# A change to a kernel

A Trainium2 kernel in raw Bass. Each change is traced through the code before it is run; then its result is given, and at the end why.

## The inputs

From the reference program:

~~~python
kernel_name = 'mk_xattn_ffn_d1_seqx_r4_7d3f17'
~~~

The reference program's inputs, by name, type and shape:

~~~text
x: float32 [2, 512, 1024]
ctx_4096: float32 [2, 1024, 1024]
L0_xattn_Wq: float32 [1024, 4096]
L0_xattn_Wk: float32 [1024, 1024]
L0_xattn_Wv: float32 [1024, 1024]
L0_xattn_Wo: float32 [4096, 1024]
L0_xattn_q_norm_w: float32 [128]
L0_xattn_k_norm_w: float32 [128]
L0_ffn_A: float32 [64, 16, 1024]
L0_ffn_B: float32 [64, 1024, 16]
L0_ffn_Wr: float32 [64, 1024]
~~~

## The kernel

This version passes the check below. Parts that the changes do not touch are left out, as marked.

~~~python
import concourse.bass as bass
from concourse import mybir
from contextlib import ExitStack
F32 = mybir.dt.float32
F32R = mybir.dt.float32r
ACT = mybir.ActivationFunctionType
ALU = mybir.AluOpType
AX = mybir.AxisListType
P = 128
NB = 2
SQ = 512
SC = 1024
SK = SC + SQ
D = 1024
# ... lines 15 to 19 left out
QT = SQ // P
KT = SK // P
CW = 512
# ... lines 23 to 33 left out
def projections(nc, x, ctx_t, w_kvq, q_norm, k_norm, ident, xt, arena_a, arena_b, loads, s_st, kd_s, v_s, q_s):
# ... lines 35 to 37 left out
    PIECE = DC * CTX_PIECE
# ... lines 39 to 52 left out
    with ExitStack() as ctx:
        def sb(name, shape, dt=F32):
            return ctx.enter_context(nc.sbuf_tensor(name, shape, dt))
        def sem(name):
            return ctx.enter_context(nc.semaphore(name))
        kvc_hi = arena_a[:, :].rearrange("p (j t) -> p j t", j=DC)
        kvc_lo = arena_b[:, :].rearrange("p (j t) -> p j t", j=DC)
        kvx_hi = sb("kvx_hi", [P, DC, SQ], F32R)
        kvx_lo = sb("kvx_lo", [P, DC, SQ], F32R)
        w_hi = sb("w_hi", [P, 2, DC, CW], F32R)
        w_lo = sb("w_lo", [P, 2, DC, CW], F32R)
        stage = sb("stage_a", [P, 2, PIECE])
# ... lines 65 to 134 left out
        def _(sp):
            def load(item, free, src):
                sp.wait_ge(s_lo, free)
                sp.dma_start(stage[:, item % 2, :].rearrange("p (j n) -> p j n", j=src.shape[1]),
                             src).then_inc(s_stage[item % 2], 16)
            with sp.Fori(0, NB) as b:
                ctx_b = ctx_t[bass.ds(b, 1), :, :].rearrange("o (j p) t -> p (o j) t", p=P)
                for i, (kind, ci, p) in enumerate(head_items):
# ... lines 143 to 147 left out
                    if i == SHARED - 1:
                        for t in range(2):
                            sp.wait_ge(s_xtr, b * 2 * QT + 2 * QT)
                            sp.dma_start(xt[:, t, :], x[bass.ds(b * SQ + t * P, P), :]).then_inc(s_x[t], 16)
                    if i == 5:
                        for t in range(2, QT):
                            sp.wait_ge(s_xtr, b * 2 * QT + 2 * QT + 2 * (t - 1))
                            sp.dma_start(xt[:, t % 2, :], x[bass.ds(b * SQ + t * P, P), :]).then_inc(s_x[t % 2], 16)
# ... lines 156 to 164 left out
            loads.key(sp, 0, 0)
            for n in range(GRP):
                loads.query(sp, 0, n)
            loads.value(sp, 0, 0)
        @block.gpsimd
        def _(pool):
            pool.sem_inc(s_lo, ITEMS)
            nc.gpsimd.memset(ident[:, :], 0.0).then_inc(s_id, 1)
            pool.wait_ge(s_id, 1)
            nc.gpsimd.affine_select(out=ident[:, :], in_=ident[:, :], compare_op=ALU.not_equal, fill=1.0, base=0,
                                    pattern=[[-1, P]], channel_multiplier=1).then_inc(s_id, 1)
            def split(item, ready, done, free, hi, lo):
                raw = stage[:, item % 2, :].rearrange("p (j n) -> p j n", j=hi.shape[1])
                pool.wait_ge(s_stage[item % 2], ready)
                pool.wait_ge(s_unit, free)
                pool.sem_inc(s_carry, 1)
# ... lines 181 to 212 left out
        def _(pe):
            pe.sem_inc(s_unit, UNITS)
            pe.sem_inc(s_xtr, 2 * QT)
            pe.sem_inc(s_tr, NORMS)
            pe.wait_ge(s_id, 2)
            def product(u, wbuf, t, rest_ready=None):
                hi, lo, cols = tokens(t)
                for j in range(DC):
                    if rest_ready is not None and j == WROWS:
                        pe.wait_ge(s_lo, rest_ready)
                    if rest_ready is not None and j in (0, WROWS, WROWS + WROWS // 2):
                        pe.wait_ge(s_flo, {0: 3, WROWS: 5, WROWS + WROWS // 2: 6}[j])
                    if rest_ready is not None and j == DC // 2:
# ... lines 226 to 229 left out
            def transposes(m, free):
                pe.wait_ge(s_elo, free)
                for h in range(HPC):
                    last = nc.tensor.transpose(ps_t[:, m % 2, h * P:(h + 1) * P],
                                               kn[:, source(m), h * P:(h + 1) * P], ident[:, :])
                last.then_inc(s_tr, 1)
            with pe.Fori(0, NB) as b:
                for u, (kind, ci, t) in enumerate(PLAN):
# ... lines 238 to 250 left out
                    if u in SPREAD_AT:
                        tt = SPREAD_AT[u]
                        for e in range(2):
# ... lines 254 to 256 left out
                            for j in range(HPC):
                                last = nc.tensor.transpose(
                                    ps_x[:, e, j * P:(j + 1) * P],
                                    xt[:, tt % 2, (e * HPC + j) * P:(e * HPC + j + 1) * P], ident[:, :])
# ... lines 261 to 292 left out
        def _(act):
            act.sem_inc(s_elo, OUTS)
            act.dma_start(wn[:, 0:1], q_norm.rearrange("(p a) -> p a", a=1)).then_inc(s_w, 16)
            act.dma_start(wn[:, 1:2], k_norm.rearrange("(p a) -> p a", a=1)).then_inc(s_w, 16)
            for i, item in enumerate(head_items[:SHARED]):
                hi, lo = split_target(*item)
                raw = stage[:, i % 2, :].rearrange("p (j n) -> p j n", j=hi.shape[1])
                act.wait_ge(s_stage[i % 2], 16 * (i // 2 + 1))
                for rows in halves(hi):
                    nc.scalar.activation(hi[:, rows, :], raw[:, rows, :], ACT.Copy).then_inc(s_fhi, 1)
            act.wait_ge(s_fhi, 2 * SHARED)
            act.sem_inc(s_hi, SHARED)
# ... lines 305 to 307 left out
            nc.scalar.activation(wqs[:, 0:1], wqs[:, 1:2], ACT.Copy, scale=wn[:, 1:2]).then_inc(s_wqs, 1)
# ... lines 309 to 316 left out
            def key_hi(m, ready, stored):
                act.wait_ge(s_tr, ready)
                act.wait_ge(s_st[m % 2], stored)
                nc.scalar.activation(e_hi[:, m % 2, :], ps_t[:, m % 2, :], ACT.Copy).then_inc(s_ehi, 1)
            def query_hi(m, ready, stored):
                act.wait_ge(s_tr, ready)
                act.wait_ge(s_st[m % 2], stored)
                nc.scalar.activation(e_hi[:, m % 2, :], ps_t[:, m % 2, :], ACT.Copy, scale=wqs[:, 0:1])\
# ... lines 325 to 335 left out
            with act.Fori(0, NB) as b:
                for u, (kind, ci, t) in enumerate(PLAN):
# ... lines 338 to 346 left out
                    if kind == "v":
# ... lines 348 to 350 left out
                        nc.scalar.activation(e_hi[:, u % 2, :], ps_u[:, u % 4, :], ACT.Copy).then_inc(s_ehi, 1)
# ... lines 352 to 354 left out
                    if u in SPREAD_AT:
                        tt = SPREAD_AT[u]
                        for e in range(2):
                            act.wait_ge(s_xtr, b * 2 * QT + 2 * QT + 2 * tt + e + 1)
                            nc.scalar.activation(
                                kvx_hi[:, e * HPC:(e + 1) * HPC, tt * P:(tt + 1) * P],
                                ps_x[:, e, :].rearrange("p (j t) -> p j t", j=HPC), ACT.Copy).then_inc(s_xhi, 1)
# ... lines 362 to 386 left out
                dst_hi, dst_lo = (q[HEADS - HPC:HEADS, bass.ds(b, 1), :, SQ - P:SQ].rearrange("h o d t -> d (h o) t")
# ... lines 388 to 390 left out
        def _(dve):
            dve.sem_inc(s_kn, NORMS)
            dve.sem_inc(s_ssum, NORMS)
            dve.sem_inc(s_xlo, 2 * QT)
            for s in range(2):
                dve.sem_inc(s_st[s], 32)
            for i, item in enumerate(head_items[:SHARED]):
                hi, lo = split_target(*item)
                raw = stage[:, i % 2, :].rearrange("p (j n) -> p j n", j=hi.shape[1])
# ... lines 400 to 404 left out
                dve.sem_inc(s_lo, 1)
# ... lines 406 to 413 left out
            def normed(u, m, slot, nth, tr_free):
                dve.wait_ge(s_sqrt, nth)
                nc.vector.reciprocal(ss[:, m % 2, 2, :], ss[:, m % 2, 1, :]).then_inc(s_rs, 1)
                dve.wait_ge(s_rs, nth)
                dve.wait_ge(s_tr, tr_free)
                nc.vector.tensor_tensor(kn[:, slot, :].rearrange("p (h d) -> p h d", h=HPC),
                                        ps_u[:, u % 4, :].rearrange("p (h d) -> p h d", h=HPC),
                                        ss[:, m % 2, 2, :].rearrange("p (h a) -> p h a", a=1).to_broadcast([P, HPC, DH]),
# ... lines 422 to 432 left out
            with dve.Fori(0, NB) as b:
                link = 0
                for u, (kind, ci, t) in enumerate(PLAN):
# ... lines 436 to 458 left out
                    if u in NORM_AT:
# ... lines 460 to 466 left out
                        dve.sem_inc(s_carry, 1)
# ... lines 468 to 473 left out
                        nc.vector.reciprocal(ln_r[:, tt % 2, 1:2], ln_r[:, tt % 2, 0:1]).then_inc(s_dv, 1)
# ... lines 475 to 491 left out
class TokenNorm:
    NE = D // CW
    def __init__(self, nc, ctx, acc, y, ident):
        def sem(name):
            return ctx.enter_context(nc.semaphore(name))
        self.nc, self.acc, self.ident = nc, acc, ident
        self.y_hi = y[:, 0:DC * SQ].rearrange("p (j t) -> p j t", j=DC)
        self.y_lo = y[:, DC * SQ:2 * DC * SQ].rearrange("p (j t) -> p j t", j=DC)
# ... lines 500 to 509 left out
    def norm_vector(self, dve, t, yn):
        nc, st, mv, r = self.nc, self.st, self.mv, self.r
        for e in range(self.NE):
            ins = nc.vector.bn_stats(st[:, e, :], self.acc[:, t, e * CW:(e + 1) * CW])
# ... lines 514 to 519 left out
        nc.vector.reciprocal(r[:, 1:2], r[:, 0:1]).then_inc(self.s_link, 1)
# ... lines 521 to 523 left out
        nc.vector.tensor_scalar(yn[:, t % 2, 0:D], self.acc[:, t, :], mv[:, 0:1], r[:, 1:2],
# ... lines 525 to 529 left out
    def spread_tensor(self, pe, t, yn, banks):
        pe.wait_ge(self.s_yn, t + 1)
        for e in range(self.NE):
            if t:
                pe.wait_ge(self.s_xlo, self.NE * (t - 1) + e + 1)
            for j in range(HPC):
                c = e * HPC + j
                last = self.nc.tensor.transpose(banks[:, e, j * P:(j + 1) * P], yn[:, t % 2, c * P:(c + 1) * P],
                                                self.ident[:, :])
            last.then_inc(self.s_xtr, 1)
    def spread_scalar(self, act, t, banks):
        n = t % QT
        for e in range(self.NE):
            act.wait_ge(self.s_xtr, self.NE * t + e + 1)
            self.nc.scalar.activation(self.y_hi[:, e * HPC:(e + 1) * HPC, n * P:(n + 1) * P],
                                      banks[:, e, :].rearrange("p (j t) -> p j t", j=HPC), ACT.Copy)\
                .then_inc(self.s_xhi, 1)
    def spread_vector(self, dve, t, banks):
        n = t % QT
        for e in range(self.NE):
            dve.wait_ge(self.s_xhi, self.NE * t + e + 1)
            rows, cols = slice(e * HPC, (e + 1) * HPC), slice(n * P, (n + 1) * P)
            self.nc.vector.tensor_tensor(self.y_lo[:, rows, cols],
                                         banks[:, e, :].rearrange("p (j t) -> p j t", j=HPC),
                                         self.y_hi[:, rows, cols].bitcast(F32), ALU.subtract).then_inc(self.s_xlo, 1)
class Loads:
    def __init__(self, nc, ctx, arena_a, arena_b, kd_s, v_s, q_s):
        def sem(name):
            return ctx.enter_context(nc.semaphore(name))
        n_kd = NB * SK
        self.k_hi = arena_a[:, 0:n_kd].rearrange("p (b t) -> p b t", b=NB)
        self.k_lo = arena_a[:, n_kd:2 * n_kd].rearrange("p (b t) -> p b t", b=NB)
        self.q_hi = arena_a[:, 2 * n_kd:].rearrange("p (n t) -> p n t", n=GRP)
        self.v_hi = arena_b[:, 0:n_kd].rearrange("p (b t d) -> p b t d", b=NB, t=KT)
        self.v_lo = arena_b[:, n_kd:2 * n_kd].rearrange("p (b t d) -> p b t d", b=NB, t=KT)
        self.q_lo = arena_b[:, 2 * n_kd:].rearrange("p (n t) -> p n t", n=GRP)
        self.kd_s, self.v_s, self.q_s = kd_s, v_s, q_s
        self.s_k = [sem("l_k0"), sem("l_k1")]
        self.s_v = [sem("l_v0"), sem("l_v1")]
        self.s_q = [sem(f"l_q{n}") for n in range(GRP)]
    def key(self, eng, g, b):
        for dst, src in zip((self.k_hi, self.k_lo), self.kd_s):
            eng.dma_start(dst[:, b, :].bitcast(F32), src[bass.ds(g, 1), b, :, :].rearrange("o d t -> d (o t)"))\
                .then_inc(self.s_k[b], 16)
    def value(self, eng, g, b):
        for dst, src in zip((self.v_hi, self.v_lo), self.v_s):
            eng.dma_start(dst[:, b, :, :].rearrange("p t d -> p (t d)").bitcast(F32),
                          src[bass.ds(g, 1), b, :, :, :].rearrange("o p t d -> p (o t d)")).then_inc(self.s_v[b], 16)
    def query(self, eng, g, n):
        for dst, src in zip((self.q_hi, self.q_lo), self.q_s):
# ... lines 580 to 586 stand in the diff
    SB = 4
    BLK = 4
    LAG_M = 12
# ... lines 590 to 596 stand in the diff
    N_WO = QT * (D // CW)
    WHALF = D // 2
    with ExitStack() as ctx:
        def sb(name, shape, dt=F32):
            return ctx.enter_context(nc.sbuf_tensor(name, shape, dt))
        def sem(name):
            return ctx.enter_context(nc.semaphore(name))
        k_hi, k_lo, q_hi, q_lo, v_hi, v_lo = loads.k_hi, loads.k_lo, loads.q_hi, loads.q_lo, loads.v_hi, loads.v_lo
        wo_hi = sb("wo_hi", [P, GRP, D], F32R)
        wo_lo = sb("wo_lo", [P, GRP, D], F32R)
        pr = sb("pr", [P, 2, 1 + BLK, SQ])
        pt_hi = sb("pt_hi", [P, 4, SQ], F32R)
        pt_lo = sb("pt_lo", [P, 3, SQ], F32R)
        o_hi = sb("o_hi", [P, GRP, SQ], F32R)
        o_lo = sb("o_lo", [P, GRP, SQ], F32R)
        oraw = hgw[:, 1, :]
        on = sb("on", [P, SQ])
        rb = sb("rb", [P, SQ])
        diag = sb("diag", [P, QT, P], F32R)
        ones = sb("ones", [P, P], F32R)
# ... lines 617 to 625 stand in the diff
        ps_s = ctx.enter_context(nc.psum_tensor("ps_s", [P, SB, CW], F32))
        ps_x = ctx.enter_context(nc.psum_tensor("ps_mx", [P, 2, CW], F32))
        ps_o = ctx.enter_context(nc.psum_tensor("ps_o", [P, SQ], F32))
        ps_m = ctx.enter_context(nc.psum_tensor("ps_m", [P, CW], F32))
        s_acc = sem("b_acc")
        s_carry = sem("b_carry")
        s_ones = sem("b_ones")
        s_whi = sem("b_whi")
        s_wlo = sem("b_wlo")
        s_wst = [sem("b_wst0"), sem("b_wst1")]
        s_mx = sem("b_mx")
        s_max = sem("b_max")
        s_nm = sem("b_nm")
        s_diag = sem("b_diag")
        s_score = sem("b_score")
        s_exp = sem("b_exp")
        s_plo = sem("b_plo")
        s_pv = sem("b_pv")
        s_blk = sem("b_blk")
# ... lines 645 to 656 stand in the diff
        s_olo = sem("b_olo")
        s_wo = sem("b_wo")
        s_add = sem("b_add")
        block = ctx.enter_context(nc.Block())
        def exists(k, y):
            return not (isinstance(k, int) and (k == 0 and y < 0 or k == KVH and y >= 0))
        def tiles(k, y):
            return k * BODY + (BODY + y + 1)
        def heads(k, n):
            return k * HB + (HB + n + 1)
        def blocks(k, m):
            return k * (3 * HB) + (3 * HB + m + 1)
        def units(k, v):
            return k * (NB * N_WO) + (NB * N_WO + v + 1)
        def at(k, s, lag):
            y = s - lag
            return y // KT if y % KT == 0 and exists(k, y) else None
        WO_SLOTS = {}
        for b in range(NB):
            for u in range(N_WO):
                raw = ((b + 1) * GRP - 1) * KT + LAG_WO + u
                WO_SLOTS[raw % BODY] = (raw // BODY, b, u)
        def wo_unit(k, s):
            if s not in WO_SLOTS:
                return None
            back, b, u = WO_SLOTS[s]
            if isinstance(k, int) and (k == 0 and back or k == KVH and not back):
                return None
            return (b * N_WO + u) - back * NB * N_WO, b, u
        def pieces_before(s):
            done = [(0 if back else 1, t, (b * N_WO + u) - back * NB * N_WO)
                    for t, (back, b, u) in WO_SLOTS.items() if t < s]
            return max(done)[2] if done else max(b * N_WO + u for back, b, u in WO_SLOTS.values() if not back) - NB * N_WO
        def sums_before(k, s):
            n = (s - LAG_SUM) // KT
            return min(n, -1) if last_units(k) else n
        LAST = max(s for s, (back, b, u) in WO_SLOTS.items() if back)
        W0 = LAST - N_WO + 1
        NORM_AT = {W0 - 14: 0, W0 - 12: 1, W0 - 10: 2, W0 - 8: 3}
        SPREAD_AT = {W0 - 13: 0, W0 - 11: 1, W0 - 9: 2, W0 - 7: 3}
        def last_units(k):
            return isinstance(k, int) and k == KVH
        def alternate(k, b):
            return last_units(k) and b == NB - 1
        def wo_bank(k, b, u):
            return ps_o[:, :] if alternate(k, b) and u % 2 else ps_m[:, :]
        def slots(k):
            return range(LAST + 1 if last_units(k) else BODY)
        def w_piece(s):
            i, off = divmod(s - 54, 4)
            return (i // 2, i % 2) if off == 0 and 0 <= i < 2 * GRP else None
        def stores_done(eng):
            for sem, count in stores:
# ... lines 710 to 719 stand in the diff
                    if exists(k, s):
                        n = s // KT
                        if s % KT == 0 and not (first and n < GRP):
                            sp.wait_ge(s_score, tiles(k, (n - GRP + 1) * KT - 1))
                            loads.query(sp, k, n)
                        if s == 1 and not first:
                            sp.wait_ge(s_score, tiles(k, GRP * KT - 1 - BODY))
                            loads.key(sp, k, 0)
                        if s == 2 and not first:
                            sp.wait_ge(s_pv, tiles(k, GRP * KT - 1 - BODY))
                            loads.value(sp, k, 0)
                        if s == LAG_S + 1:
                            sp.wait_ge(s_score, tiles(k, -1))
                            loads.key(sp, k, 1)
                        if s == LAG_V + 2:
                            sp.wait_ge(s_pv, tiles(k, -1))
                            loads.value(sp, k, 1)
                        if s in (51, 55, 63, 71):
                            h = (51, 55, 63, 71).index(s)
# ... lines 739 to 758 stand in the diff
            with sp.Fori(1, KVH) as k:
                run(k)
            run(KVH)
            sp.dma_start(hgw[:, 0, :].rearrange("p (j n) -> p j n", j=DC),
                         wr_t.rearrange("(j p) n -> p j n", p=P)).then_inc(s_wr, 16)
        @block.gpsimd
        def _(pool):
            pool.sem_inc(s_wlo, 2 * GRP)
            pool.sem_inc(s_plo, BODY)
            pool.sem_inc(s_on, HB)
            stores_done(pool)
            nc.gpsimd.memset(ones[:, :].bitcast(F32), 1.0).then_inc(s_ones, 1)
            def run(k):
                for s in slots(k):
                    y = s - LAG_S
                    if exists(k, y):
                        pool.wait_ge(s_exp, tiles(k, y))
                        pool.wait_ge(s_pv, tiles(k, y - 3))
                        nc.gpsimd.tensor_tensor(pt_lo[:, y % 3, :], pr[:, y // BLK % 2, 1 + y % BLK, :],
                                                pt_hi[:, y % 4, :].bitcast(F32), ALU.subtract).then_inc(s_plo, 1)
# ... lines 779 to 785 stand in the diff
                        h, half = w_piece(s)
                        i = 2 * h + half
                        cols = slice(half * WHALF, (half + 1) * WHALF)
                        pool.wait_ge(s_wst[h % 2], k * 32 + 16 * (h // 2 + 1))
                        pool.wait_ge(s_wo, units(k, -1))
                        pool.sem_inc(s_carry, 1)
                        nc.gpsimd.tensor_scalar(wo_hi[:, h, cols], stage[:, h % 2, cols], 1.0, 1.0, ALU.mult, ALU.mult)\
                            .then_inc(s_whi, 1)
                        pool.wait_ge(s_whi, k * (2 * GRP) + (i + 1))
                        nc.gpsimd.tensor_tensor(wo_lo[:, h, cols], stage[:, h % 2, cols],
                                                wo_hi[:, h, cols].bitcast(F32), ALU.subtract).then_inc(s_wlo, 1)
            run(0)
            with pool.Fori(1, KVH) as k:
                run(k)
            run(KVH)
        @block.tensor
        def _(pe):
            pe.sem_inc(s_mx, BODY)
            pe.sem_inc(s_score, BODY)
            pe.sem_inc(s_pv, BODY)
            pe.sem_inc(s_sum, HB)
            pe.sem_inc(s_wo, NB * N_WO)
            pe.wait_ge(s_ones, 1)
            def run(k):
                for s in slots(k):
# ... lines 811 to 817 stand in the diff
                    y = s - LAG_S
                    if exists(k, y):
                        n, j = y // KT, y % KT
                        bank = ps_s[:, j % SB, :]
                        pe.wait_ge(s_exp, tiles(k, y - SB))
                        if j == 0:
                            pe.wait_ge(s_diag, heads(k, n))
                        if j < SB:
                            nc.tensor.matmul(bank, ones[:, :], diag[:, :, :].rearrange("p i q -> p (i q)"),
                                             start=True, stop=False, skip_group_check=True)
                        b, r, ks = n % HB // GRP, n % GRP, slice(j * P, (j + 1) * P)
                        nc.tensor.matmul(bank, k_hi[:, b, ks], q_hi[:, r, :], start=False, stop=False,
                                         skip_group_check=True)
                        nc.tensor.matmul(bank, k_hi[:, b, ks], q_lo[:, r, :], start=False, stop=False,
                                         skip_group_check=True)
                        nc.tensor.matmul(bank, k_lo[:, b, ks], q_hi[:, r, :], start=False, stop=True,
                                         skip_group_check=True).then_inc(s_score, 1)
                    y = s - LAG_M
                    if exists(k, y):
                        n, e = y // KT, y % KT
                        i, c = 2 * (e // 6) + e % 2, e % 6 // 2
                        b, r = n % HB // GRP, n % GRP
                        if e == 0:
                            pe.wait_ge(loads.s_q[r], k * 64 + 32 * (n // GRP + 1))
                            if r == 0:
                                pe.wait_ge(loads.s_k[b], k * 32 + 32)
                        pe.wait_ge(s_max, tiles(k, y - 2))
                        nc.tensor.matmul(ps_x[:, i % 2, :], q_hi[:, r, i * P:(i + 1) * P],
                                         k_hi[:, b, c * CW:(c + 1) * CW], start=c == 0, stop=True,
                                         skip_group_check=True).then_inc(s_mx, 1)
                    y = s - LAG_V
                    if exists(k, y):
                        n, j = y // KT, y % KT
                        b = n % HB // GRP
                        if y % (GRP * KT) == 0:
                            pe.wait_ge(loads.s_v[b], k * 32 + (32 if y >= 0 else 0))
                        if j == 0:
                            pe.wait_ge(s_oraw, heads(k, n - 1))
                        pe.wait_ge(s_plo, tiles(k, y))
                        split_matmul(nc, ps_o[:, :], v_hi[:, b, j, :], v_lo[:, b, j, :],
                                     pt_hi[:, y % 4, :], pt_lo[:, y % 3, :], j == 0, j == KT - 1).then_inc(s_pv, 1)
                    if wo_unit(k, s):
                        v, b, u = wo_unit(k, s)
                        last_head = v // N_WO * GRP + GRP - 1
                        if u == 0:
                            pe.wait_ge(s_olo, heads(k, last_head))
                            if b == 0:
                                pe.wait_ge(s_wlo, k * (2 * GRP) + (4 * GRP if v >= 0 else 2 * GRP))
                        if alternate(k, b) and u == 1:
# ... lines 867 to 873 stand in the diff
                                                wo_hi[:, h, ws], wo_lo[:, h, ws], h == 0, h == GRP - 1)
                        last.then_inc(s_wo, 1)
                    if last_units(k) and s in SPREAD_AT:
                        norm.spread_tensor(pe, SPREAD_AT[s], stage, ps_x)
            run(0)
            with pe.Fori(1, KVH) as k:
                run(k)
            run(KVH)
        @block.scalar
# ... lines 883 to 889 stand in the diff
                for s in slots(k):
                    n = at(k, s, LAG_V + KT)
                    if n is not None:
                        act.wait_ge(s_pv, tiles(k, n * KT + KT - 1))
                        act.wait_ge(s_on, heads(k, n - 1))
                        nc.scalar.activation(oraw, ps_o[:, :], ACT.Copy).then_inc(s_oraw, 1)
                    y = s - LAG_S
                    if exists(k, y):
                        j = y % KT
                        act.wait_ge(s_score, tiles(k, y))
                        act.wait_ge(s_plo, tiles(k, y - 2 * BLK))
                        act.wait_ge(s_blk, blocks(k, y // BLK - 2))
                        nc.scalar.activation(pr[:, y // BLK % 2, 1 + y % BLK, :], ps_s[:, j % SB, :], ACT.Exp)
                        act.wait_ge(s_pv, tiles(k, y - 4))
                        nc.scalar.activation(pt_hi[:, y % 4, :], ps_s[:, j % SB, :], ACT.Exp).then_inc(s_exp, 1)
                    n = at(k, s, LAG_S + 14)
                    if n is not None:
# ... lines 907 to 917 stand in the diff
                        if h == 0:
                            act.wait_ge(s_wo, units(k, n // GRP * N_WO - 1))
                        act.wait_ge(s_on, heads(k, n))
                        nc.scalar.activation(o_hi[:, h, :], on[:, :], ACT.Copy).then_inc(s_ohi, 1)
                    if last_units(k) and s in NORM_AT:
                        norm.norm_scalar(act, NORM_AT[s])
                    if last_units(k) and s in SPREAD_AT:
                        norm.spread_scalar(act, SPREAD_AT[s], ps_x)
            run(0)
            with act.Fori(1, KVH) as k:
                run(k)
            run(KVH)
        @block.vector
        def _(dve):
            dve.sem_inc(s_max, BODY)
            dve.sem_inc(s_blk, 3 * HB)
            dve.sem_inc(s_rshi, HB)
            dve.sem_inc(s_rslo, HB)
            dve.sem_inc(s_ri, HB)
            dve.sem_inc(s_olo, HB)
            dve.sem_inc(s_add, NB * N_WO)
            dve.sem_inc(s_nm, HB)
            dve.sem_inc(s_diag, HB)
            dve.sem_inc(s_ohi, HB)
            stores_done(dve)
            def run(k):
                for s in slots(k):
                    y = s - LAG_S - 1
                    if exists(k, y) and y % BLK == BLK - 1:
                        m = y // BLK
                        here, nth = m % 2, m % 3
                        dve.wait_ge(s_exp, tiles(k, y))
                        dve.wait_ge(s_blk, blocks(k, m - 1))
                        if nth == 2:
                            dve.wait_ge(s_rslo, heads(k, m // 3 - 1))
                        dst = rsum[:, :] if nth == 2 else pr[:, 1 - here, 0, :]
                        terms = pr[:, here, (0 if nth else 1):, :].rearrange("p n q -> p q n")
                        nc.vector.tensor_reduce(dst, terms, AX.X, ALU.add).then_inc(s_blk, 1)
                    n = at(k, s, LAG_S + 15)
                    if n is not None:
                        dve.wait_ge(s_rshi, heads(k, n))
                        nc.vector.tensor_tensor(rs_lo[:, :], rsum[:, :], rs_hi[:, :].bitcast(F32), ALU.subtract)\
# ... lines 960 to 968 stand in the diff
                        dve.wait_ge(s_ohi, heads(k, n))
                        nc.vector.tensor_tensor(o_lo[:, h, :], on[:, :], o_hi[:, h, :].bitcast(F32), ALU.subtract)\
                            .then_inc(s_olo, 1)
                    y = s - LAG_M
                    if exists(k, y):
                        n, e = y // KT, y % KT
                        i, c = 2 * (e // 6) + e % 2, e % 6 // 2
                        dve.wait_ge(s_mx, tiles(k, y))
                        nc.vector.reduce_max(mx[:, n % 2, i, c:c + 1], ps_x[:, i % 2, :], AX.X).then_inc(s_max, 1)
                        if e == KT - 1:
                            dve.wait_ge(s_max, tiles(k, y))
                            nc.vector.tensor_reduce(nm[:, n % 2, :], mx[:, n % 2, :, :], AX.X, ALU.max, negate=True)\
                                .then_inc(s_nm, 1)
                            dve.wait_ge(s_nm, heads(k, n))
                            dve.wait_ge(s_score, tiles(k, (n - 1) * KT + SB - 1))
                            nc.vector.tensor_tensor(
                                diag[:, :, :], ident[:, :].rearrange("p (a q) -> p a q", a=1).to_broadcast([P, QT, P]),
                                nm[:, n % 2, :].rearrange("p (i a) -> p i a", a=1).to_broadcast([P, QT, P]),
                                ALU.mult).then_inc(s_diag, 1)
                    if wo_unit(k, s):
                        v, b, u = wo_unit(k, s)
                        if isinstance(k, int) and k == 0 and u == 0:
                            dve.wait_ge(s_acc, 16)
                        dve.wait_ge(s_wo, units(k, v))
                        part = acc[:, b * QT + u // 2, u % 2 * CW:(u % 2 + 1) * CW]
                        nc.vector.tensor_tensor(part, part, wo_bank(k, b, u), ALU.add).then_inc(s_add, 1)
                    if last_units(k) and s in NORM_AT:
                        if NORM_AT[s] == 0:
                            dve.wait_ge(s_wlo, KVH * (2 * GRP) + 2 * GRP)
                            dve.wait_ge(s_add, units(k, -N_WO - 1))
                        norm.norm_vector(dve, NORM_AT[s], stage)
                    if last_units(k) and s in SPREAD_AT:
                        norm.spread_vector(dve, SPREAD_AT[s], ps_x)
            run(0)
            with dve.Fori(1, KVH) as k:
                run(k)
            run(KVH)
def experts(nc, a_t, b_r, acc, ident, stage, hgw, arena_b, norm, s_wr, out):
    TOP = 8
    TAKEN = -3.0e38
    MC = KR // P
    RC = P // EXPERTS
    NE = D // CW
    NV = QT * NE
    with ExitStack() as ctx:
        def sb(name, shape, dt=F32):
            return ctx.enter_context(nc.sbuf_tensor(name, shape, dt))
        def sem(name):
            return ctx.enter_context(nc.semaphore(name))
        y_hi, y_lo = norm.y_hi, norm.y_lo
        wr_raw = hgw[:, 0, :].rearrange("p (j n) -> p j n", j=DC)
        h_hi = arena_b[:, 0:MC * SQ].rearrange("p (m t) -> p m t", m=MC)
        h_lo = arena_b[:, MC * SQ:].rearrange("p (m t) -> p m t", m=MC)
        b_hi = sb("b_hi", [P, MC, D], F32R)
# ... lines 1023 to 1028 left out
        gx = sb("gx", [P, SQ])
        hg = hgw
# ... lines 1031 to 1035 left out
        ps_h = ctx.enter_context(nc.psum_tensor("ps_h", [P, 2, SQ], F32))
        ps_y = ctx.enter_context(nc.psum_tensor("ps_y", [P, 2, CW], F32))
        ps_g = ctx.enter_context(nc.psum_tensor("ps_g", [P, SQ], F32))
# ... lines 1039 to 1072 left out
        def _(sp):
            a_view = a_t.rearrange("(j p) n -> p j n", p=P)
            for i, (b, m) in enumerate(ITEMS):
                if i >= 2:
                    sp.wait_ge(s_lo, i - 1)
                sp.dma_start(stage[:, i % 2, :].rearrange("p (j n) -> p j n", j=DC),
# ... lines 1079 to 1085 left out
        def _(pool):
            for i, (b, m) in enumerate(ITEMS):
                pool.wait_ge(s_stage[i % 2], 16 * (i // 2 + 1))
                raw = stage[:, i % 2, :]
# ... lines 1090 to 1096 left out
        def _(pe):
            for kind, b, n in STEPS:
                if kind == "t":
                    norm.spread_tensor(pe, b * QT + n, yn, ps_x)
                elif kind == "r":
                    if b == 0:
                        pe.wait_ge(s_wrlo, 1)
                    pe.wait_ge(norm.s_xlo, NE * QT * (b + 1))
# ... lines 1105 to 1110 left out
                elif kind == "s":
# ... lines 1112 to 1114 left out
                    for i in range(QT):
                        last = nc.tensor.transpose(ps_r[:, i, :], gx[0:EXPERTS, i * P:(i + 1) * P],
                                                   ident[0:EXPERTS, 0:EXPERTS])
                    last.then_inc(s_rtr, 1)
                elif kind == "h":
# ... lines 1120 to 1125 left out
                    for j in range(DC):
                        if n == 1 and j == DC - 2:
                            pe.wait_ge(s_gate, RC * (b + 1))
                            for i in range(QT):
                                last = nc.tensor.transpose(ps_g[:, i * P:(i + 1) * P], gates[:, i, :], ident[:, :])
# ... lines 1131 to 1149 left out
        def _(act):
            act.wait_ge(s_wr, 16)
            nc.scalar.activation(wr_hi[:, :, :], wr_raw, ACT.Copy).then_inc(s_wrhi, 1)
            for kind, b, n in STEPS:
                t = b * QT + n
                if kind == "n":
                    norm.norm_scalar(act, t)
                elif kind == "t":
                    if b == 1 and n == 0:
                        act.wait_ge(s_h, MC)
                    norm.spread_scalar(act, t, ps_x)
                elif kind == "r":
# ... lines 1162 to 1164 left out
                    nc.scalar.activation(gx[0:EXPERTS, :], ps_g[0:EXPERTS, :], ACT.Copy).then_inc(s_sc, 1)
# ... lines 1166 to 1170 left out
                elif kind == "h":
                    if n > 0:
                        m = n - 1
                        q = b * MC + m
                        if m == 0:
# ... lines 1176 to 1178 left out
                            nc.scalar.activation(gx[:, :], ps_g[:, :], ACT.Copy).then_inc(s_gx, 1)
# ... lines 1180 to 1182 left out
                        nc.scalar.activation(h_hi[:, m, :], hg[:, m % 2, :], ACT.Copy).then_inc(s_hhi, 1)
                        if b == 0:
                            act.wait_ge(s_b[m % 2], 16 * (m // 2 + 1))
                            nc.scalar.activation(b_hi[:, m, :], yn[:, m % 2, :], ACT.Copy)\
                                .then_inc(s_bhi, 1)
                elif kind == "y":
                    q = b * NV + n
                    act.wait_ge(s_ot, q + 1)
                    act.dma_start(out[(b * QT + n // NE) * P:(b * QT + n // NE + 1) * P,
                                      n % NE * CW:(n % NE + 1) * CW],
                                  acc[:, b * QT + n // NE, n % NE * CW:(n % NE + 1) * CW]).then_inc(s_out, 16)
            act.wait_ge(s_out, 16 * NB * NV)
        @block.vector
        def _(dve):
# ... lines 1197 to 1204 left out
            for kind, b, n in STEPS:
                t = b * QT + n
                if kind == "n":
                    if t == QT:
                        dve.wait_ge(s_blo, MC)
                    norm.norm_vector(dve, t, yn)
                elif kind == "t":
                    norm.spread_vector(dve, t, ps_x)
                elif kind == "s":
# ... lines 1214 to 1235 left out
                    link(nc.vector.reciprocal(row[:, 2, :], row[:, 1, :]))
                    link(nc.vector.tensor_scalar(row[:, 3, :], row[:, 2, :], GATE_SCALE, None, ALU.mult))
                    for r in range(RC):
                        nc.vector.tensor_tensor(gates[:, :, r * EXPERTS:(r + 1) * EXPERTS], z[:, 1, :, :],
                                                row[:, 3, :].rearrange("p (t a) -> p t a", a=1)
                                                .to_broadcast([P, QT, EXPERTS]), ALU.mult).then_inc(s_gate, 1)
                elif kind == "h":
                    if n > 0:
                        m = n - 1
                        q = b * MC + m
                        dve.wait_ge(s_h, q + 1)
                        dve.wait_ge(s_gx, b + 1)
                        if q >= 2:
                            dve.wait_ge(s_hlo, q - 1)
                        nc.vector.tensor_tensor(hg[:, m % 2, :], ps_h[:, m % 2, :], gx[:, :], ALU.mult)\
                            .then_inc(s_hg, 1)
                        dve.wait_ge(s_hhi, q + 1)
                        nc.vector.tensor_tensor(h_lo[:, m, :], hg[:, m % 2, :], h_hi[:, m, :].bitcast(F32),
                                                ALU.subtract).then_inc(s_hlo, 1)
                        if b == 0:
                            dve.wait_ge(s_bhi, m + 1)
                            nc.vector.tensor_tensor(b_lo[:, m, :], yn[:, m % 2, :],
                                                    b_hi[:, m, :].bitcast(F32), ALU.subtract).then_inc(s_blo, 1)
                elif kind == "y":
                    q = b * NV + n
                    dve.wait_ge(s_y, q + 1)
                    part = acc[:, b * QT + n // NE, n % NE * CW:(n % NE + 1) * CW]
                    nc.vector.tensor_tensor(part, part, ps_y[:, n % 2, :], ALU.add).then_inc(s_ot, 1)
def cross_attention_and_experts(nc, x, ctx_t, w_kvq, q_norm, k_norm, wo, a_t, b_r, wr_t, out):
    x_rows = x.rearrange("b s d -> (b s) d")
    out_rows = out.rearrange("b s d -> (b s) d")
# ... lines 1267 to 1274 stand in the diff
        arena_b = outer.enter_context(nc.sbuf_tensor("arena_b", [P, DC * SC], F32R))
        stage = outer.enter_context(nc.sbuf_tensor("stage", [P, 2, D], F32))
        s_st = [outer.enter_context(nc.semaphore(n)) for n in ("a_st0", "a_st1")]
        loads = Loads(nc, outer, arena_a, arena_b, kd_s, v_s, q_s)
        stores = projections(nc, x_rows, ctx_t, w_kvq, q_norm, k_norm, ident, stage, arena_a, arena_b, loads, s_st,
                             kd_s, v_s, q_s)
        with ExitStack() as ctx:
            acc = ctx.enter_context(nc.sbuf_tensor("acc", [P, NB * QT, D], F32))
# ... lines 1283 to 1289 stand in the diff
    import concourse.bacc as bacc
    from concourse.bass_utils import run_bass_kernel_spmd as run
    nc = bacc.Bacc("TRN2", target_bir_lowering=False, num_devices=1)
    g = {k: np.asarray(v) for k, v in inputs.items()}
    arrays = {
        "in_x": np.ascontiguousarray(g["x"]),
        "in_ctx_t": np.ascontiguousarray(g["ctx_4096"].transpose(0, 2, 1)),
        "in_w_kvq": np.concatenate([g["L0_xattn_Wk"], g["L0_xattn_Wv"], g["L0_xattn_Wq"]], axis=1),
        "in_q_norm": g["L0_xattn_q_norm_w"],
        "in_k_norm": g["L0_xattn_k_norm_w"],
        "in_wo": g["L0_xattn_Wo"],
        "in_a_t": np.ascontiguousarray(g["L0_ffn_A"].transpose(2, 1, 0).reshape(D, KR)),
        "in_b_r": np.ascontiguousarray(g["L0_ffn_B"].transpose(2, 0, 1).reshape(KR, D)),
        "in_wr_t": np.ascontiguousarray(g["L0_ffn_Wr"].T),
    }
    ins = [nc.dram_tensor(n, a.shape, F32, kind="ExternalInput").ap() for n, a in arrays.items()]
    out = nc.dram_tensor("out_0", (NB, SQ, D), F32, kind="ExternalOutput").ap()
    cross_attention_and_experts(nc, *ins, out)
    r = run(nc, [arrays], core_ids=[0])
    return r.results[0]["out_0"]
~~~

## The check

Each version is built for the chip and then run in the instruction-level simulator with its race detector on. The run must end, and the outputs must be finite and agree with the reference within bounds. A version can fail by a data race, a semaphore race, a deadlock, NaN or inf, wrong values, a read of memory that it has not written, or a refusal by the build. The simulator fills memory that was never written with NaN and refuses most reads of bytes that still belong to an earlier tile.

## Change 1, to the kernel above

~~~diff
--- before.py
+++ after.py
@@ -580,7 +580,7 @@
             eng.dma_start(dst[:, n % GRP, :].bitcast(F32),
                           src[bass.ds(g * GRP + n % GRP, 1), n // GRP, :, :].rearrange("o d t -> d (o t)"))\
                 .then_inc(self.s_q[n % GRP], 16)
-def attention(nc, stores, loads, wo, x, wr_t, acc, ident, stage, hgw, l_s, r_s, norm, s_wr):
+def attention(nc, stores, loads, wo, x, wr_t, acc, ident, stage, hgw, norm, s_wr):
     NBLK = SK // CW
     HB = NB * GRP
     BODY = HB * KT
@@ -590,7 +590,7 @@
     LAG_S = LAG_M + 15
     LAG_V = LAG_S + 3
     LAG_SUM = LAG_S + 16
-    LAG_RI = LAG_S + 21
+    LAG_RI = LAG_S + 16
     LAG_ON = LAG_S + 25
     LAG_OLO = LAG_S + 27
     LAG_WO = LAG_S + 28
@@ -617,9 +617,6 @@
         rsum = sb("rsum", [P, SQ])
         rs_hi = sb("rs_hi", [P, SQ], F32R)
         rs_lo = sb("rs_lo", [P, SQ], F32R)
-        lrow = sb("lrow", [1, SQ])
-        lq = sb("lq", [P, QT])
-        ri = sb("ri", [P, QT])
         mx = sb("mx", [P, 2, QT, NBLK])
         nm = sb("nm", [P, 2, QT])
         first_exp = sb("first_exp", [P, 1])
@@ -645,12 +642,7 @@
         s_rshi = sem("b_rshi")
         s_rslo = sem("b_rslo")
         s_sum = sem("b_sum")
-        s_lrow = sem("b_lrow")
-        s_d1 = sem("b_d1")
-        s_lq = sem("b_lq")
         s_ri = sem("b_ri")
-        s_d2 = sem("b_d2")
-        s_rb = sem("b_rb")
         s_oraw = sem("b_oraw")
         s_on = sem("b_on")
         s_ohi = sem("b_ohi")
@@ -710,10 +702,6 @@
                 eng.wait_ge(sem, count)
         @block.sync
         def _(sp):
-            sp.sem_inc(s_d1, 16 * HB)
-            sp.sem_inc(s_d2, 16 * HB)
-            sp.sem_inc(s_lq, 16 * HB)
-            sp.sem_inc(s_rb, 16 * HB)
             def run(k):
                 for s in slots(k):
                     first = isinstance(k, int) and k == 0
@@ -739,20 +727,6 @@
                             sp.wait_ge(s_wlo, k * (2 * GRP) + (2 * GRP + 2 * (h - 1)))
                             sp.dma_start(stage[:, h % 2, :], wo[bass.ds(k * (GRP * DH) + h * DH, DH), :])\
                                 .then_inc(s_wst[h % 2], 16)
-                    n = at(k, s, LAG_SUM + 1)
-                    if n is not None:
-                        sp.wait_ge(s_lrow, heads(k, n))
-                        sp.dma_start(l_s[:, :], lrow[:, :]).then_inc(s_d1, 16)
-                        sp.wait_ge(s_d1, 16 * heads(k, n))
-                        sp.dma_start(lq[:, :], l_s.rearrange("o (p e) -> (o p) e", e=QT)).then_inc(s_lq, 16)
-                    n = at(k, s, LAG_RI)
-                    if n is not None:
-                        sp.wait_ge(s_ri, heads(k, n))
-                        sp.wait_ge(s_rb, 16 * heads(k, n - 1))
-                        sp.dma_start(r_s.rearrange("o (p e) -> (o p) e", e=QT), ri[:, :]).then_inc(s_d2, 16)
-                        sp.wait_ge(s_d2, 16 * heads(k, n))
-                        sp.wait_ge(s_on, heads(k, n - 1))
-                        sp.dma_start(rb[:, :], r_s[0:1, :].to_broadcast([P, SQ])).then_inc(s_rb, 16)
             stores_done(sp)
             sp.dma_start(acc[:, :, :], x.rearrange("(t p) d -> p t d", p=P)).then_inc(s_acc, 16)
             run(0)
@@ -779,7 +753,7 @@
                     n = at(k, s, LAG_ON)
                     if n is not None:
                         pool.wait_ge(s_oraw, heads(k, n))
-                        pool.wait_ge(s_rb, 16 * heads(k, n))
+                        pool.wait_ge(s_ri, heads(k, n))
                         pool.wait_ge(s_olo, heads(k, n - 1))
                         nc.gpsimd.tensor_tensor(on[:, :], oraw, rb[:, :], ALU.mult).then_inc(s_on, 1)
                     if w_piece(s) and exists(k, s):
@@ -811,7 +785,7 @@
                     n = at(k, s, LAG_SUM)
                     if n is not None:
                         pe.wait_ge(s_rslo, heads(k, n))
-                        pe.wait_ge(s_lrow, heads(k, n - 1))
+                        pe.wait_ge(s_ri, heads(k, n - 1))
                         pe.wait_ge(s_add, units(k, pieces_before(s)))
                         nc.tensor.matmul(ps_m[:, :], ones[:, :], rs_hi[:, :], start=True, stop=False)
                         nc.tensor.matmul(ps_m[:, :], ones[:, :], rs_lo[:, :], start=False, stop=True).then_inc(s_sum, 1)
@@ -867,7 +841,7 @@
                             pe.wait_ge(s_oraw, heads(k, -1))
                         else:
                             pe.wait_ge(s_add, units(k, v - 1 - (1 if alternate(k, b) and u > 1 else 0)))
-                        pe.wait_ge(s_lrow, heads(k, sums_before(k, s)))
+                        pe.wait_ge(s_ri, heads(k, sums_before(k, s)))
                         qs, ws = slice(u // 2 * P, (u // 2 + 1) * P), slice(u % 2 * CW, (u % 2 + 1) * CW)
                         for h in range(GRP):
                             last = split_matmul(nc, wo_bank(k, b, u), o_hi[:, h, qs], o_lo[:, h, qs],
@@ -883,7 +857,6 @@
         def _(act):
             act.sem_inc(s_exp, BODY)
             act.sem_inc(s_oraw, HB)
-            act.sem_inc(s_lrow, HB)
             stores_done(act)
             nc.scalar.activation(first_exp[:, :], ident[:, 0:1], ACT.Exp)
             def run(k):
@@ -907,11 +880,6 @@
                         act.wait_ge(s_blk, blocks(k, 3 * n + 2))
                         act.wait_ge(s_sum, heads(k, n - 1))
                         nc.scalar.activation(rs_hi[:, :], rsum[:, :], ACT.Copy).then_inc(s_rshi, 1)
-                    n = at(k, s, LAG_SUM)
-                    if n is not None:
-                        act.wait_ge(s_sum, heads(k, n))
-                        act.wait_ge(s_d1, 16 * heads(k, n - 1))
-                        nc.scalar.activation(lrow[:, :], ps_m[0:1, :], ACT.Copy).then_inc(s_lrow, 1)
                     n = at(k, s, LAG_OLO - 1)
                     if n is not None:
                         h = n % GRP
@@ -960,9 +928,12 @@
                             .then_inc(s_rslo, 1)
                     n = at(k, s, LAG_RI)
                     if n is not None:
-                        dve.wait_ge(s_lq, 16 * heads(k, n))
-                        dve.wait_ge(s_d2, 16 * heads(k, n - 1))
-                        nc.vector.reciprocal(ri[:, :], lq[:, :]).then_inc(s_ri, 1)
+                        dve.wait_ge(s_sum, heads(k, n))
+                        dve.wait_ge(s_on, heads(k, n - 1))
+                        nc.vector.reciprocal(rb[:, 0:SQ // 2], ps_m[:, 0:SQ // 2])
+                    n = at(k, s, LAG_RI + 1)
+                    if n is not None:
+                        nc.vector.reciprocal(rb[:, SQ // 2:], ps_m[:, SQ // 2:]).then_inc(s_ri, 1)
                     n = at(k, s, LAG_OLO)
                     if n is not None:
                         h = n % GRP
@@ -1267,8 +1238,6 @@
     kd_s = [nc.dram_tensor(n, (KVH, NB, P, SK), F32, kind="Internal").ap() for n in ("kd_hi_s", "kd_lo_s")]
     v_s = [nc.dram_tensor(n, (KVH, NB, P, KT, DH), F32, kind="Internal").ap() for n in ("v_hi_s", "v_lo_s")]
     q_s = [nc.dram_tensor(n, (HEADS, NB, P, SQ), F32, kind="Internal").ap() for n in ("q_hi_s", "q_lo_s")]
-    l_s = nc.dram_tensor("l_s", (1, SQ), F32, kind="Internal").ap()
-    r_s = nc.dram_tensor("r_s", (1, SQ), F32, kind="Internal").ap()
     with ExitStack() as outer:
         ident = outer.enter_context(nc.sbuf_tensor("ident", [P, P], F32))
         arena_a = outer.enter_context(nc.sbuf_tensor("arena_a", [P, DC * SC], F32R))
@@ -1283,7 +1252,7 @@
             hgw = ctx.enter_context(nc.sbuf_tensor("hgw", [P, 2, SQ], F32))
             norm = TokenNorm(nc, ctx, acc, arena_a, ident)
             s_wr = ctx.enter_context(nc.semaphore("c_wr"))
-            attention(nc, stores, loads, wo, x_rows, wr_t, acc, ident, stage, hgw, l_s, r_s, norm, s_wr)
+            attention(nc, stores, loads, wo, x_rows, wr_t, acc, ident, stage, hgw, norm, s_wr)
             experts(nc, a_t, b_r, acc, ident, stage, hgw, arena_b, norm, s_wr, out_rows)
 def kernel(**inputs):
     import numpy as np
~~~

### Trace

1. The hunks in order.
 - `attention` loses the parameters `l_s, r_s`.
 - `LAG_RI` goes from `LAG_S + 21` to `LAG_S + 16`.
 - The SBUF tensors `lrow`, `lq` and `ri` go.
 - The semaphores `s_lrow`, `s_d1`, `s_lq`, `s_d2` and `s_rb` go; `s_ri` stays.
 - sync: four pre-increments and both DMA round trips go.
 - gpsimd: the multiply into `on` waits on `s_ri` instead of `s_rb`.
 - tensor, sum: `s_lrow` of head n-1 becomes `s_ri` of head n-1.
 - tensor, Wo unit: `s_lrow` of `sums_before(k, s)` becomes `s_ri` with the same index.
 - scalar: the pre-increment of `s_lrow` and the copy from `ps_m` go.
 - vector: two half reciprocals go from `ps_m` to `rb`, at slots `LAG_RI` and `LAG_RI + 1`; only the second increments `s_ri`.
 - The DRAM tensors `l_s` and `r_s` and the call's arguments go.

2. Constants. KT = 1536/128 = 12 and QT = 4. `arena_a` has 8·1024 = 8192 columns per partition. The keys take 2·2·1536 = 6144, which leaves 2048 = GRP·512, so GRP = 4. HB = 8, BODY = 96, N_WO = 4·2 = 8. LAG_M = 12, LAG_S = 27, LAG_SUM = 43, LAG_RI = 43 (it was 48), LAG_ON = 52, LAG_OLO = 54, LAG_WO = 55.

3. Values and operands. The `ones` matmul puts the column sums into all 128 rows of `ps_m`, so the reciprocal of `ps_m` has the layout that the broadcast of `r_s` gave. Columns 0:256 and 256:512 together cover `rb` [P, 512]. VectorE reads fp32 PSUM and writes fp32 SBUF, with one PSUM input, which the Trainium skill's PSUM page allows. This closes.

4. Does gpsimd read the first half of `rb` before it lands? Only the second reciprocal carries `.then_inc(s_ri, 1)`. Both are VectorE instructions; the Trainium skill calls that queue strict FIFO, and its VectorE page says that a next op normally starts only after the pipe empties, while warning that this is no visibility fence for a same-engine read. Here the reader is another engine, gated on the completion of the later instruction, with other Vector work possible in between. The shape is at most a possible hazard, not a certain one.

5. Is `rb` overwritten while gpsimd still reads it? Vector waits `s_on` at `heads(k, n - 1)` before the first half. For k=0, n=0 that is 8, met by the pre-increment `pool.sem_inc(s_on, HB)`. For n=1 it is 9, which comes from the multiply of head 0. The second half follows in program order behind the same wait. Closed by `dve.wait_ge(s_on, heads(k, n - 1))`.

6. Is `ps_m` overwritten by the next sum while it is read? The sum of head n waits `s_ri >= heads(k, n - 1)`, and that increment is the second half's. For k=0, n=0 the value is 8, from `dve.sem_inc(s_ri, HB)`. For n=1 it is 9, raised at vector slot 44, well before tensor slot 55. Closed.

7. Can a sum and its reciprocal block each other? Sum n stands at tensor slot 43+12n and needs `s_rslo` from vector slot 42+12n, and `s_add` for pieces at slots before s. Vector's first half at slot 43+12n needs only `s_sum`. No cycle here.

8. The Wo units also write `ps_m` and wait on `s_ri` at `sums_before(k, s)`. Does a unit share a slot with a sum? `raw = ((b + 1) * GRP - 1) * KT + LAG_WO + u`. For b=0 this is 91..98, so slots 91..95 (back 0) and 0..2 (back 1). For b=1 it is 139..146, so slots 43..50 (back 1). Sums stand at 43+12n modulo 96: 43, 55, 67, 79, 91, 7, 19, 31. Slots 43 and 91 coincide, each with u=0.

9. First pass, k=0. At slot 43 the unit has back 1, so `wo_unit` gives None. At slots 0..2 likewise. The first live unit is slot 91, with b=0, u=0, v=0.

10. Tensor at slot 91. Sum n = (91-43)/12 = 4 runs first: it waits `s_ri >= heads(0, 3)` = 12. That is 8 pre-increments plus heads 0..3, whose second halves stand at vector slots 44, 56, 68 and 80, so it is met. Later in the slot comes the unit. It waits `s_olo >= heads(0, 3)` = 12, raised by vector at slot 54+36 = 90, which is met. It then waits `pe.wait_ge(s_ri, heads(k, sums_before(k, s)))`. `last_units(0)` is false, so `sums_before` is (91-43)//12 = 4, and the value is 0+8+5 = 13.

11. Where does increment 13 come from? From head 4's second reciprocal, at `at(k, s, LAG_RI + 1)`: s - 44 = 48, so slot 92. Apart from the pre-increment, no other line increments `s_ri`, so the count is 12 until vector reaches slot 92.

12. What does vector have to pass in slot 91? The first half waits `s_sum` for head 4, which step 10's sum raises, and `s_on` of head 3. Then, still in slot 91, `if wo_unit(k, s):` applies with v=0, and `dve.wait_ge(s_wo, units(k, v))` wants 0+16+1 = 17. `s_wo` starts at 16 by `pe.sem_inc(s_wo, NB * N_WO)`; the 17th is `last.then_inc(s_wo, 1)` of the very unit that stands behind `s_ri >= 13`.

13. Could the tensor wait be skipped? It stands outside the `if`/`else` on `alternate`, so every unit meets it. Could vector reach slot 92 first? Its stream is in order, with the wait ahead of the reciprocal. Tensor waits on vector's slot 92, and vector waits on tensor's slot 91. Before the change, `s_lrow` of head 4 was raised by scalar in its own slot 91, and scalar waits on no later unit there, so no such cycle existed.

14. Remaining places. The gpsimd multiply at slot 52+12n waits for an `s_ri` from vector slot 44+12n, which is in time. No printed line keeps a wait on a removed semaphore, and the removed DRAM names are gone from signature and call. SBUF use only shrinks.

15. Weighing. The half without an increment (step 4) is at most a possible hazard. The cycle at k=0, slot 91 is certain on every schedule: `s_ri` stays at 12 with 13 wanted, and `s_wo` stays at 16 with 17 wanted. The forecast is a deadlock between the tensor and vector engines at the first Wo unit.

Verdict before the run: it deadlocks (chance of passing: 3 in 100).

### Result

The version deadlocked.

~~~text
DeadlockException: Deadlock detected!
simulate(): machine quiescent with 48 timeline(s) still parked — deadlock:
  core 0 I-11161: parked on SemWait { wait: SyncWait { sync_type: semaphore, id: 172, ant_name: Some("b_wo"), wait_mode: sem_ge_imm, wait_value: Some(17), wait_reg: None }, receive_overhead_ns: 7 }
  core 0 I-13699: parked on SemWait { wait: SyncWait { sync_type: semaphore, id: 159, ant_name: Some("b_score"), wait_mode: sem_ge_reg, wait_value: None, wait_reg: Some("SP_tmp_5219") }, receive_overhead_ns: 0 }
  core 0 I-5611: parked on SemWait { wait: SyncWait { sync_type: semaphore, id: 160, ant_name: Some("b_exp"), wait_mode: sem_ge_imm, wait_value: Some(162), wait_reg: None }, receive_overhead_ns: 8 }
[cut]
~~~

## Trying a fix

Steps 10 to 13 found this. `b_wo` 17 is vector's add at slot 91; `b_exp` 162 is gpsimd at slot 92, merely starved; `b_score` is sync. Tensor's `s_ri` 13 falls in the cut part. Both halves must precede vector's add, also at looped slot 43.

~~~diff
--- before.py
+++ after.py
@@ -932,6 +932,4 @@
                         dve.wait_ge(s_on, heads(k, n - 1))
                         nc.vector.reciprocal(rb[:, 0:SQ // 2], ps_m[:, 0:SQ // 2])
-                    n = at(k, s, LAG_RI + 1)
-                    if n is not None:
                         nc.vector.reciprocal(rb[:, SQ // 2:], ps_m[:, SQ // 2:]).then_inc(s_ri, 1)
                     n = at(k, s, LAG_OLO)
~~~

Vector now raises `s_ri` in the sum's own slot, ahead of the `s_wo` wait. The sum stands first in tensor's slot and needs only earlier vector work, so the cycle goes. Counts and space stay equal. The remaining risk is the first half without its own increment; the scalar engine's `pr` write before `s_exp` has the same shape in the passing kernel, so this should hold. Chance of passing: 91 in 100.

The patched version passed the check.

The printed messages show vector's side of the cycle; tensor's wait for `s_ri` 13 is read from the code. The pass confirms the cause. The patch cures the fault: the reciprocal that raises `s_ri` now stands ahead of vector's `s_wo` wait, at slot 91 and, in the loop, at slot 43. It gives up the spread of the two halves over two slots, and with it the other vector work between them; the rest of the change stays. The patched version was not run on a chip.

## Why change 1 failed

The rule comes from the code: each engine's stream passes its waits in order, so an increment must not stand behind a wait for work that itself waits on that increment. Before the change `s_lrow` came from scalar, ahead of any wait of scalar on that unit. A chip would hang as well (not run); the Trainium skill's page on hangs names unsatisfiable semaphore waits as a cause.

The trace in hindsight. The forecast of a deadlock was right, and steps 10 to 12 decided it. Step 7 leaves out one wait: it says that vector's first half needs only `s_sum`, but `dve.wait_ge(s_on, heads(k, n - 1))` stands before it too, as steps 5 and 12 say. That does not touch the deciding steps. The doubt in step 4, that the first half reciprocal carries no increment, is not settled by the deadlock; the patched version keeps that half without an increment and passed, so the checker accepts it there, which settles nothing about the chip. No deciding step rested on a left-out line.

To carry over. When an increment moves to another engine or to a later place in a stream, list the work that stands behind each wait on it. Then check that in the new producer's stream the increment stands ahead of every wait that needs that work, directly or through another engine. A slot that the waiter and such work share is the first place to look.
